# A change to a kernel

A Trainium2 kernel in raw Bass. Each change is traced through the code before it is run; then its result is given, and at the end why.

## The inputs

The reference program's inputs, by name, type and shape:

~~~text
x: float32 [8, 100, 256]
ctx_1024: float32 [8, 361, 256]
mask_Bx1x1xS2_bk0: bool [8, 1, 1, 361]
L0_xattn_Wq: float32 [256, 256]
L0_xattn_Wk: float32 [256, 256]
L0_xattn_Wv: float32 [256, 256]
L0_xattn_Wo: float32 [256, 256]
L0_xattn_rel_bias: float32 [16, 32]
L0_ffn_w_gate: float32 [768, 256]
L0_ffn_w_up: float32 [768, 256]
L0_ffn_w_down: float32 [256, 768]
~~~

## The kernel

This version passes the check below. Parts that the changes do not touch are left out, as marked.

~~~python
from contextlib import ExitStack
import numpy as np
import concourse.bass as bass
from concourse import mybir
ALU = mybir.AluOpType
ACT = mybir.ActivationFunctionType
AX = mybir.AxisListType
F32 = mybir.dt.float32
F32R = mybir.dt.float32r
BF16 = mybir.dt.bfloat16
I16 = mybir.dt.int16
U16 = mybir.dt.uint16
U8 = mybir.dt.uint8
RMAX = bass.bass_isa.ReduceOp.max
P = 128
B, TQ, TK, DM = 8, 100, 361, 256
H, DK = 16, 16
GH = 4
NG = H // GH
NI = B * NG
NH = NI * GH
KC = DM // P
NT = 3
KT = (TK + NT - 1) // NT
TKE = TK + TK % 2
TKP = NT * KT
HW = 4 * DK
PW = 2 * (HW + DK)
NTOK = B * TQ
HALF = NTOK // 2
FF = 768
FC = FF // P
WBLK = 32
NBLK = FC * DM // WBLK
NREL = TQ + TK - 1
NBUCKET = 32
MASKED = float(2.0 ** 100)
LN_EPS = 1e-5
PRODUCTS = [(0, 0), (0, 1), (1, 0)]
ACT_QMAX = 32767.0
W_QMAX = 7.0
MIN_SCALE = 1e-12
UBITS = 65536.0
ROUND = 1.5 * 2.0 ** 23
FAR_FROM = [8, 12, 16, 23, 32, 46, 64, 91]
def bucket_of(rel):
    dist = abs(rel)
    bucket = dist if dist < 8 else 7 + sum(dist >= d for d in FAR_FROM)
    return bucket + (NBUCKET // 2 if rel > 0 else 0)
def build(nc, x, ctxT, mask, wqT, wkT, wvT, woT, relT, w_gate, w_up, w_down, onehot, hmask, ident, out):
    rel_row = nc.dram_tensor("rel_row", [H, NREL], F32, kind="Internal")
    with ExitStack() as ctx:
        def sb(name, shape, dt=F32):
            return ctx.enter_context(nc.sbuf_tensor(name, shape, dt))
        def sem(name):
            return ctx.enter_context(nc.semaphore(name))
        bank = [ctx.enter_context(nc.psum_tensor(f"bank{n}", [P, 512], F32)) for n in range(8)]
# ... lines 58 to 64 left out
        region_x = sb("region_x", [P, B * DM])
        region_xT = sb("region_xT", [P, KC * NTOK])
        x_sb = sb("x_sb", [TQ, B, DM])
# ... lines 68 to 81 left out
        xn = region_x[0:TQ, :].rearrange("p (b d) -> p b d", b=B)
# ... lines 83 to 92 left out
        rsum = sb("rsum", [P, 2, TQ])
        attnT = region_xT[:].rearrange("p (s n) -> p s n", s=NI // 2)
        stats = sb("stats", [TQ, B, 6])
        mv = sb("mv", [TQ, B, 2])
        veps = sb("veps", [TQ, B])
        rstd = sb("rstd", [TQ, B])
        mhalf = sb("mhalf", [TQ, B])
        wmax = sb("wmax", [P, 3, NBLK])
        wscale = sb("wscale", [P, 3, NBLK])
        winv = sb("winv", [P, 3, NBLK])
        part = sb("part", [P, 5, 2 * FC])
        amax = sb("amax", [P, 5])
        gmax = sb("gmax", [P, 5])
        scl = sb("scl", [P, 5, 4])
        unit = sb("unit", [P, 2])
        wT = region_k[:, 0:6 * FC * DM].rearrange("p (m s n) -> p m s n", m=3, s=2)
        xq = region_q[:, 0:2 * KC * NTOK].rearrange("p (s k n) -> p s k n", s=2, k=KC)
        oq = [t[:, 0:FC * NTOK].rearrange("p (k n) -> p k n", k=FC) for t in (region_q, region_k)]
        gate, up = (t[:, 0:FC * NTOK].rearrange("p (c n) -> p c n", c=FC) for t in (region_ctx, region_bias))
        g_int, u_int = (region_v[:, m * FC * NTOK // 2:(m + 1) * FC * NTOK // 2].bitcast(I16).rearrange("p (c n) -> p c n", c=FC)
                        for m in range(2))
        s_int = region_ffw[:, 0:FC * NTOK // 2].bitcast(U16).rearrange("p (c n) -> p c n", c=FC)
        x_int = region_w[:, 0:KC * NTOK // 2].bitcast(I16).rearrange("p (c n) -> p c n", c=KC)
        loaded = {n: sem(f"loaded_{n}") for n in ("x", "wq", "wk", "wv", "wo", "const", "mask", "ffw")}
        ctx_loaded = [sem(f"ctx_loaded{b}") for b in range(B)]
        relrow_stored, bias_loaded, out_stored = sem("relrow_stored"), sem("bias_loaded"), sem("out_stored")
        dve_step, pool_step = sem("dve_step"), sem("pool_step")
        ln_var, ln_rstd, xn_done = sem("ln_var"), sem("ln_rstd"), sem("xn_done")
        winv_done, wdiv_done, wround_done, ffw_done = sem("winv_done"), sem("wdiv_done"), sem("wround_done"), sem("ffw_done")
        fill_done, mask_done = sem("fill_done"), sem("mask_done")
        pad_done = sem("pad_done")
        job_done, act_evac, dve_evac = sem("job_done"), sem("act_evac"), sem("dve_evac")
        qm_high, qm_low, bias_ready, v_ready = sem("qm_high"), sem("qm_low"), sem("bias_ready"), sem("v_ready")
        scores_ready, z_done, prob_ready, t_ready = sem("scores_ready"), sem("z_done"), sem("prob_ready"), sem("t_ready")
        pt_ready = sem("pt_ready")
        o_ready, rsum_done, attn_done = sem("o_ready"), sem("rsum_done"), sem("attn_done")
        wo_made, res_done = sem("wo_made"), sem("res_done")
        w_turned, w_high, w_low = sem("w_turned"), sem("w_high"), sem("w_low")
        x_turned, xint_act, xint_dve = sem("x_turned"), sem("xint_act"), sem("xint_dve")
        x_high, x_low = sem("x_high"), sem("x_low")
        amax_ready, gmax_ready, scale_ready = sem("amax_ready"), sem("gmax_ready"), sem("scale_ready")
        gu_made, gu_copied, gint_done = sem("gu_made"), sem("gu_copied"), sem("gint_done")
        sig_done, sint_done, h_done = sem("sig_done"), sem("sint_done"), sem("h_done")
        uint_done, hint_done, o_done = sem("uint_done"), sem("hint_done"), sem("o_done")
        oint_done, o_high, o_low = sem("oint_done"), sem("o_high"), sem("o_low")
        down_made, y_done = sem("down_made"), sem("y_done")
        XT_BEFORE, Q_BEFORE = 3, 4
        def of_batch(b):
            return [("k", b, m) for m in range(KC)] + [("v", b, t) for t in range(NT)]
        jobs = [("rel", 0, 0)]
        for b in range(B):
# ... lines 144 to 148 left out
        def on_dve(n):
            return jobs[n][0] in ("q", "k")
        def dve_after(n):
            return sum(on_dve(m) for m in range(n + 1))
        def bank_free(eng, n):
            if n >= 8:
                eng.wait_ge(act_evac, n - 7)
                if on_dve(n - 8):
                    eng.wait_ge(dve_evac, dve_after(n - 8))
        first_job, last_job = {}, {}
        for n, (kind, _, _) in enumerate(jobs):
            first_job.setdefault(kind, n)
            last_job[kind] = n
        half_used = jobs.index(("v", 3, NT - 1)) + 1
        WGROUPS = 9
        W_GATE, W_UP = 3, 6
        GROUPS = 4 * FC
        def group(r):
            return r // (2 * FC), r // FC % 2, r % FC
        FILLS = 7
        SCALES_AFTER, ROUND_AFTER = (2, 3, 4), (4, 5, 6)
        block = ctx.enter_context(nc.Block())
        @block.sync
        def _(sp):
            sp.dma_start(onehot_sb[:], onehot).then_inc(loaded["const"], 16)
            sp.dma_start(rel_sb[:], relT).then_inc(loaded["const"], 16)
            sp.dma_start(wk_sb, wkT.rearrange("(c p) m -> p c m", p=P)).then_inc(loaded["wk"], 16)
            for b in range(B):
                sp.dma_start(ctxT_sb[:, b], ctxT[:, b]).then_inc(ctx_loaded[b], 16)
            sp.wait_ge(act_evac, first_job["rel"] + 1)
            sp.dma_start(rel_row.ap(), relrow_sb[:]).then_inc(relrow_stored, 16)
            sp.wait_ge(relrow_stored, 16)
            window = bass.AP(rel_row, 0, [[1, TQ], [NREL, H], [1, TK]])
            sp.dma_start(bias_sb[:], window).then_inc(bias_loaded, 16)
            for c in range(B // 2):
                sp.wait_ge(y_done, 2 * c + 2)
                sp.dma_start(out[:, 2 * c:2 * c + 2, :], x_sb[:, 2 * c:2 * c + 2, :]).then_inc(out_stored, 16)
            sp.wait_ge(out_stored, 16 * (B // 2))
        def turned(c):
            return bank[c][:, 0:4 * TQ].rearrange("p (k n) -> p k n", k=KC)
        def of_tokens(t, c):
            return t[:, :, 2 * c * TQ:2 * (c + 1) * TQ]
        @block.gpsimd
        def _(pool):
            steps = [0]
            def link(ins):
                steps[0] += 1
                ins.then_inc(pool_step, 1)
                pool.wait_ge(pool_step, steps[0])
            pool.dma_start(mask_u8, mask.rearrange("b n -> (b n)").partition_broadcast(TQ)).then_inc(loaded["mask"], 16)
            nc.gpsimd.memset(mhalf[:], -0.5).then_inc(fill_done, 1)
            nc.gpsimd.memset(kst[:, :, TK:].bitcast(F32), 0.0).then_inc(fill_done, 1)
            nc.gpsimd.memset(amax[:], 0.0).then_inc(fill_done, 1)
            def rsqrt_of_var(n):
                pool.wait_ge(ln_var, n)
                link(nc.gpsimd.tensor_scalar(veps[:], mv[:, :, 1], LN_EPS, None, ALU.add))
                nc.gpsimd.tensor_tensor(rstd[:], veps[:], mhalf[:], ALU.pow).then_inc(ln_rstd, 1)
            rsqrt_of_var(1)
            pool.wait_ge(loaded["mask"], 16)
            nc.gpsimd.tensor_scalar(mask_add[:].rearrange("p b n -> p (b n)"), mask_u8, -1.0, MASKED,
                                    ALU.add, ALU.mult).then_inc(mask_done, 1)
            def prepare(b, g, i):
                u = g % 2
                pool.wait_ge(loaded["const"], 64)
                if not (isinstance(i, int) and i < 2):
                    pool.wait_ge(scores_ready, i * GH - GH)
                nc.gpsimd.tensor_tensor(
                    qm[:, u, 0], qh[:, bass.ds(i, 1), :].bitcast(F32).to_broadcast([P, GH, TQ]),
                    hmask_sb[:].unsqueeze(2).to_broadcast([P, GH, TQ]), ALU.mult).then_inc(qm_high, 1)
                for h in (0, GH // 2):
                    taken = i * GH - 2 * GH + h + GH // 2
                    if not isinstance(i, int):
                        taken = pool.to_reg(taken)
                    pool.wait_ge(mask_done, 1)
                    if not (isinstance(i, int) and i < 2):
                        pool.wait_ge(z_done, taken)
                    nc.gpsimd.tensor_tensor(
                        mbias[:, u, h:h + GH // 2], bias_sb[:, g * GH + h:g * GH + h + GH // 2, :],
                        mask_add[:, bass.ds(b, 1), :].to_broadcast([TQ, GH // 2, TK]), ALU.add).then_inc(bias_ready, 1)
            def blocks(m):
                return ffw[:, m, :].rearrange("p (n k) -> p n k", k=WBLK)
            for m in range(3):
                pool.wait_ge(winv_done, m + 1)
                nc.gpsimd.tensor_tensor(blocks(m), blocks(m), winv[:, m, :].unsqueeze(2).to_broadcast([P, NBLK, WBLK]),
                                        ALU.mult).then_inc(wdiv_done, 1)
            for m in range(3):
                pool.wait_ge(wround_done, m + 1)
                nc.gpsimd.tensor_tensor(blocks(m), blocks(m), wscale[:, m, :].unsqueeze(2).to_broadcast([P, NBLK, WBLK]),
                                        ALU.mult).then_inc(ffw_done, 1)
            pool.wait_ge(job_done, last_job["xT"] + 1)
            pairs = v_st[:].rearrange("p u t a w -> p (u t a) w")
            for at, n, value in ((0, 2 * DK, 0.0), (2 * DK, DK, 1.0), (3 * DK, HW, 0.0), (HW + 3 * DK, DK, 1.0)):
                nc.gpsimd.memset(pairs[:, :, at:at + n], value).then_inc(fill_done, 1)
            pool.wait_ge(act_evac, last_job["q"] + 1)
            pool.wait_ge(dve_evac, dve_after(last_job["q"]))
            pool.wait_ge(bias_loaded, 16)
            pool.wait_ge(job_done, half_used)
            for g in range(NG):
                prepare(0, g, g)
            with nc.gpsimd.Fori(1, B) as b:
                for g in range(NG):
                    prepare(b, g, b * NG + g)
            rsqrt_of_var(2)
            def over_partitions(n):
                pool.wait_ge(amax_ready, n + 1)
                nc.gpsimd.partition_all_reduce(gmax[:, n:n + 1], amax[:, n:n + 1], P, RMAX).then_inc(gmax_ready, 1)
            for n in range(5):
                over_partitions(n)
        @block.tensor
        def _(pe):
            pe.wait_ge(loaded["const"], 64)
            for n, (kind, a, c) in enumerate(jobs):
                bk = bank[n % 8]
                bank_free(pe, n)
                if kind == "rel":
                    mm = nc.tensor.matmul(bk[0:H, 0:NREL], rel_sb[:], onehot_sb[:], start=True, stop=True)
                elif kind == "xT":
                    pe.wait_ge(xn_done, a + 1)
                    for j in range(2):
                        for k in range(KC):
# ... lines 269 to 307 left out
            def weigh(p, j):
# ... lines 309 to 312 left out
                if j % GH == 0:
                    pe.wait_ge(v_ready, i + 1)
                    if not (isinstance(i, int) and i < 2):
                        pe.wait_ge(attn_done, i - 1)
                for t in range(NT):
                    mm = nc.tensor.matmul(o, v_st[:, u, t, pair, second * HW:(second + 1) * HW],
# ... lines 319 to 349 left out
            weigh(NI // 2 - 1, 7)
            def turn_weights(r):
                m, c = r // 3, r % 3
                bk = bank[4 + r % 4]
                if r >= 4:
                    pe.wait_ge(w_low, r - 3)
                for j in range(4):
                    n = 4 * c + j
                    at = (n % FC) * DM + (n // FC) * P if m < 2 else (n % KC) * FF + (n // KC) * P
                    mm = nc.tensor.transpose(bk[:, j * P:(j + 1) * P], ffw[:, m, at:at + P], ident_sb[:])
                mm.then_inc(w_turned, 1)
# ... lines 361 to 363 left out
            turn_weights(0)
            turn_weights(1)
            pe.wait_ge(loaded["wo"], 16)
            for c in range(B // 2):
                pe.wait_ge(attn_done, 2 * NG * (c + 1))
                for j in range(2):
                    for k in range(KC):
                        mm = nc.tensor.matmul(bank[c][0:TQ, j * DM:(j + 1) * DM], attnT[:, (2 * c + j) * KC + k, :],
                                              wo_sb[:, k, :], start=(k == 0), stop=(k == KC - 1))
                mm.then_inc(wo_made, 1)
            for r in range(2, 6):
                turn_weights(r)
            for c in range(B // 2):
                pe.wait_ge(res_done, c + 1)
                pe.wait_ge(xn_done, B // 2 + c + 1)
                for j in range(2):
                    for k in range(KC):
                        mm = nc.tensor.transpose(bank[c][:, (2 * k + j) * TQ:(2 * k + j + 1) * TQ],
                                                 xn[:, 2 * c + j, k * P:(k + 1) * P], ident_sb[0:TQ, 0:TQ])
                mm.then_inc(x_turned, 1)
            for r in range(6, WGROUPS):
# ... lines 385 to 400 left out
            def down(b, k, ws, xs):
                first, final = (k == 0 and (ws, xs) == PRODUCTS[0]), (k == FC - 1 and (ws, xs) == (0, 1))
                return nc.tensor.matmul(bank[b][0:TQ, 0:DM], oq[xs][:, k, b * TQ:(b + 1) * TQ],
                                        wT[:, 2, ws, k * DM:(k + 1) * DM], start=first, stop=final)
# ... lines 405 to 419 left out
        def _(act):
            act.dma_start(x_sb[:], x).then_inc(loaded["x"], 16)
            act.dma_start(ident_sb[:], ident).then_inc(loaded["const"], 16)
            act.dma_start(hmask_sb[:], hmask).then_inc(loaded["const"], 16)
            act.dma_start(wv_sb[:], wvT.rearrange("(c p) m -> p c m", p=P)).then_inc(loaded["wv"], 16)
            act.dma_start(wq_sb, wqT.rearrange("(c p) g m -> p c g m", p=P)).then_inc(loaded["wq"], 16)
            act.dma_start(ffw[:, 0, :].rearrange("p (c i) -> p c i", c=FC),
                          w_gate.rearrange("(c p) i -> p c i", p=P)).then_inc(loaded["ffw"], 16)
            act.dma_start(ffw[:, 1, :].rearrange("p (c i) -> p c i", c=FC),
                          w_up.rearrange("(c p) i -> p c i", p=P)).then_inc(loaded["ffw"], 16)
            act.dma_start(ffw[:, 2, :].rearrange("p (c i) -> p c i", c=KC),
                          w_down.rearrange("(c p) i -> p c i", p=P)).then_inc(loaded["ffw"], 16)
            act.dma_start(wo_sb[:], woT.rearrange("(c p) m -> p c m", p=P)).then_inc(loaded["wo"], 16)
            for n, (kind, a, c) in enumerate(jobs):
                bk = bank[n % 8]
                act.wait_ge(job_done, n + 1)
                if kind == "rel":
                    ins = nc.scalar.copy(relrow_sb[:], bk[0:H, 0:NREL])
# ... lines 438 to 447 left out
                else:
                    if n == first_job["v"]:
                        act.wait_ge(mask_done, 1)
                    ins = nc.scalar.copy(v_sb[:, a * NG:(a + 1) * NG, c],
                                         bk[0:KT, 0:DM].rearrange("p (g h d) -> p g h d", g=NG, h=GH))
                ins.then_inc(act_evac, 1)
            def stage_values(i, u):
                if not (isinstance(i, int) and i < 2):
                    act.wait_ge(o_ready, i * GH - GH)
                nc.scalar.copy(v_st[:, u].rearrange("p t a (c w) -> p (t a) c w", c=2)[:, :, :, 0:DK],
                               v_sb[:, bass.ds(i, 1)].rearrange("p i t (a c) d -> p (i t a) c d", c=2)).then_inc(v_ready, 1)
            def exponent(p, j, m):
                act.wait_ge(z_done, m + 1)
                nc.scalar.activation(prob[:, j % 4, 0:TK], prob[:, j % 4, 0:TK], ACT.Exp, bias=nmax[:, j % 4:j % 4 + 1],
                                     scale=-1.0).then_inc(prob_ready, 1)
            def two_steps(p, last):
                for j in range(8):
                    n = p * 8 + j
                    if not (last and j == 7):
                        exponent(p, (j + 1) % 8, n + 1)
                    act.wait_ge(t_ready, n + 1)
                    if not (isinstance(n, int) and n < 4):
                        act.wait_ge(o_ready, n - 3)
                    nc.scalar.copy(pT[:, j % 4, :], bank[4 + j % 2][0:KT, 0:NT * TQ]).then_inc(pt_ready, 1)
                    if j == 1:
                        stage_values(p * 2 + 1, 1)
                    if j == 5 and not last:
                        stage_values(p * 2 + 2, 0)
            act.wait_ge(fill_done, FILLS)
            act.wait_ge(act_evac, len(jobs))
            stage_values(0, 0)
            exponent(0, 0, 0)
# ... lines 480 to 483 left out
            def weights_high(r):
                act.wait_ge(w_turned, r + 1)
                nc.scalar.copy(wT[:, r // 3, 0, r % 3 * 512:(r % 3 + 1) * 512], bank[4 + r % 4][:]).then_inc(w_high, 1)
            for r in range(6):
                weights_high(r)
            act.wait_ge(scale_ready, 1)
            for c in range(B // 4):
                act.wait_ge(x_turned, c + 1)
                nc.scalar.activation(of_tokens(x_int, c), turned(c), ACT.Copy, scale=scl[:, 0, 2:3]).then_inc(xint_act, 1)
            for c in range(B // 2):
                if c < B // 4:
                    act.wait_ge(xint_act, c + 1)
                else:
                    act.wait_ge(xint_dve, c - B // 4 + 1)
                nc.scalar.copy(of_tokens(xq[:, 0], c), of_tokens(x_int, c)).then_inc(x_high, 1)
            for r in range(6, WGROUPS):
                weights_high(r)
            def copy_group(r):
                m, hf, fc = group(r)
                act.wait_ge(gu_made, r + 1)
                nc.scalar.copy((gate, up)[m][:, fc, hf * HALF:(hf + 1) * HALF], bank[r % 8][:, 0:HALF]).then_inc(gu_copied, 1)
            for r in range(2 * FC + 2):
                copy_group(r)
            act.wait_ge(scale_ready, 2)
            for fc in range(FC):
                act.wait_ge(gint_done, fc + 1)
                nc.scalar.activation(gate[:, fc, :], g_int[:, fc, :], ACT.Sigmoid, scale=scl[:, 1, 1:2]).then_inc(sig_done, 1)
                if fc < FC - 1:
                    copy_group(2 * FC + 2 + 2 * fc)
                act.wait_ge(sig_done, fc + 1)
                nc.scalar.activation(s_int[:, fc, :], gate[:, fc, :], ACT.Copy, scale=UBITS).then_inc(sint_done, 1)
                if fc < FC - 1:
                    copy_group(2 * FC + 3 + 2 * fc)
            act.wait_ge(scale_ready, 3)
            for fc in range(FC):
                nc.scalar.activation(u_int[:, fc, :], up[:, fc, :], ACT.Copy, scale=scl[:, 2, 3:4]).then_inc(uint_done, 1)
                if fc > 0:
                    act.wait_ge(scale_ready, 4)
                    nc.scalar.activation(g_int[:, fc, :], gate[:, fc, :], ACT.Copy, scale=scl[:, 3, 3:4]).then_inc(hint_done, 1)
        @block.vector
        def _(dve):
            steps = [0]
            def link(ins):
                steps[0] += 1
                ins.then_inc(dve_step, 1)
                dve.wait_ge(dve_step, steps[0])
            def variance():
                for b in range(B):
                    ins = nc.vector.bn_aggr(mv[:, b, :], stats[:, b, :])
                ins.then_inc(ln_var, 1)
            def normalize_tokens(b):
                ins = nc.vector.tensor_scalar(xn[:, b, :], x_sb[:, b, :], mv[:, b, 0:1], rstd[:, b:b + 1],
                                              ALU.subtract, ALU.mult)
                if b % 2 == 1:
                    ins.then_inc(xn_done, 1)
            def weight_scales(m):
                link(nc.vector.tensor_reduce(wmax[:, m, :], ffw[:, m, :].rearrange("p (n k) -> p n k", k=WBLK), AX.X, ALU.max,
                                             apply_absolute_value=True))
                link(nc.vector.tensor_scalar(wscale[:, m, :], wmax[:, m, :], 1.0 / W_QMAX, MIN_SCALE, ALU.mult, ALU.max))
                nc.vector.reciprocal(winv[:, m, :], wscale[:, m, :]).then_inc(winv_done, 1)
            def round_weights(m):
                dve.wait_ge(wdiv_done, m + 1)
                link(nc.vector.tensor_scalar(ffw[:, m, :], ffw[:, m, :], ROUND, -ROUND, ALU.add, ALU.add))
                nc.vector.tensor_scalar(ffw[:, m, :], ffw[:, m, :], W_QMAX, -W_QMAX - 1.0, ALU.min, ALU.max).then_inc(wround_done, 1)
            dve.wait_ge(loaded["x"], 16)
            for b in range(B):
                ins = nc.vector.bn_stats(stats[:, b, :], x_sb[:, b, :])
            link(ins)
            variance()
            for n, (kind, a, c) in enumerate(jobs):
                if not on_dve(n):
                    continue
                bk = bank[n % 8]
                dve.wait_ge(act_evac, n + 1)
                if kind == "q":
                    part_of = [t[:].rearrange("p (b g) q -> p b g q", g=NG)[:, c * B // 2:(c + 1) * B // 2, a, :] for t in (qh, ql)]
                    ins = nc.vector.tensor_tensor(part_of[1], bk[:, 0:HALF].rearrange("p (b q) -> p b q", q=TQ),
                                                  part_of[0].bitcast(F32), ALU.subtract)
                else:
                    lo, hi = kst[64:P, a * NG + 2 * c, 0:TK], kst[0:64, a * NG + 2 * c, 0:TK]
                    nc.vector.tensor_tensor(lo, bk[0:64, 0:TK], hi.bitcast(F32), ALU.subtract)
                    lo, hi = kst[0:64, a * NG + 2 * c + 1, 0:TK], kst[64:P, a * NG + 2 * c + 1, 0:TK]
                    ins = nc.vector.tensor_tensor(lo, bk[64:P, 0:TK], hi.bitcast(F32), ALU.subtract)
                ins.then_inc(dve_evac, 1)
                if (kind, c) == ("k", KC - 1):
                    if a == 0:
                        dve.wait_ge(ln_rstd, 1)
                        for b in range(B):
                            normalize_tokens(b)
                    if a in SCALES_AFTER:
                        dve.wait_ge(loaded["ffw"], 48)
                        weight_scales(SCALES_AFTER.index(a))
                    if a in ROUND_AFTER:
                        round_weights(ROUND_AFTER.index(a))
            def mask_low(i, u):
                if not (isinstance(i, int) and i < 2):
                    dve.wait_ge(scores_ready, i * GH - GH)
                for h in range(GH):
                    ins = nc.vector.tensor_scalar(qm[:, u, 1, h, :], ql[:, bass.ds(i, 1), :].rearrange("p a n -> p (a n)").bitcast(F32),
                                                  hmask_sb[:, h:h + 1], None, ALU.mult)
                ins.then_inc(qm_low, 1)
            def biased(j, m, i):
                if j % 2 == 0:
                    dve.wait_ge(bias_ready, i * 2 + j % GH // 2 + 1)
                if not (isinstance(m, int) and m < 4):
                    dve.wait_ge(t_ready, m - 3)
                made = m + 1 if isinstance(m, int) else dve.to_reg(m + 1)
                dve.wait_ge(pad_done, 1)
                dve.wait_ge(scores_ready, made)
                nc.vector.tensor_tensor_reduce(
                    out=prob[:, j % 4, 0:TK], in0=bank[j % 4][0:TQ, 0:TK], in1=mbias[:, (j // GH) % 2, j % GH, :],
                    scale=-1.0, scalar=3.0e38, op0=ALU.add, op1=ALU.min,
                    accum_out=nmax[:, j % 4:j % 4 + 1]).then_inc(z_done, 1)
            def invert_sums(i, u):
                dve.wait_ge(o_ready, i * GH + GH)
                o = bank[6 + u]
                nc.vector.reciprocal(rsum[:, u, :], o[:, 0:TQ]).then_inc(rsum_done, 1)
            def normalize(i, u, s):
                o = bank[6 + u]
                dve.wait_ge(rsum_done, i + 1)
                for pair in range(2):
                    values, sums = pair * HW, pair * HW + 2 * DK
                    rows = (2 * u + pair) * 2 * DK
                    ins = nc.vector.tensor_tensor(
                        attnT[rows:rows + 2 * DK, bass.ds(s, 1), :].rearrange("p a n -> p (a n)"), o[values:values + 2 * DK, 0:TQ],
                        rsum[sums:sums + 2 * DK, u, :], ALU.mult)
                ins.then_inc(attn_done, 1)
            def two_steps(p, last):
                for j in range(8):
                    if not (last and j + 2 >= 8):
                        biased((j + 2) % 8, p * 8 + j + 2, p * 2 + (j + 2) // GH)
                    if j % GH == 1 and not last:
                        mask_low(p * 2 + 2 + j // GH, j // GH)
                    if j % GH >= 2 and not (isinstance(p, int) and p == 0 and j < GH):
                        if j % GH == 2:
                            invert_sums(p * 2 + j // GH - 1, 1 - j // GH)
                        else:
                            normalize(p * 2 + j // GH - 1, 1 - j // GH, p + j // GH - 1)
# ... lines 622 to 629 left out
            with nc.vector.Fori(1, NI // 2 - 1) as p:
                two_steps(p, False)
            two_steps(NI // 2 - 1, True)
            invert_sums(NI - 1, 1)
            normalize(NI - 1, 1, NI // 2 - 1)
            def weights_low(r):
                dve.wait_ge(w_high, r + 1)
                wcols = slice(r % 3 * 512, (r % 3 + 1) * 512)
                nc.vector.tensor_tensor(wT[:, r // 3, 1, wcols], bank[4 + r % 4][:], wT[:, r // 3, 0, wcols].bitcast(F32),
                                        ALU.subtract).then_inc(w_low, 1)
            weights_low(0)
            weights_low(1)
            for c in range(B // 2):
                dve.wait_ge(wo_made, c + 1)
                pair = x_sb[:, 2 * c:2 * c + 2, :]
                nc.vector.tensor_tensor(pair, bank[c][0:TQ, :].rearrange("p (j d) -> p j d", j=2), pair,
                                        ALU.add).then_inc(res_done, 1)
                dve.wait_ge(res_done, c + 1)
                for b in (2 * c, 2 * c + 1):
                    ins = nc.vector.bn_stats(stats[:, b, :], x_sb[:, b, :])
            link(ins)
            variance()
            weights_low(2)
            weights_low(3)
            dve.wait_ge(ln_rstd, 2)
            for c in range(B // 2 + 1):
                if c < B // 2:
                    normalize_tokens(2 * c)
                    normalize_tokens(2 * c + 1)
                if c > 0:
                    dve.wait_ge(xn_done, B // 2 + c)
                    ins = nc.vector.tensor_reduce(part[0:TQ, 0, c - 1:c], xn[:, 2 * c - 2:2 * c, :], AX.XY, ALU.max,
                                                  apply_absolute_value=True)
            link(ins)
            nc.vector.tensor_reduce(amax[0:TQ, 0:1], part[0:TQ, 0, 0:B // 2], AX.X, ALU.max).then_inc(amax_ready, 1)
            weights_low(4)
            def scale_of(n, s_in):
                t, s, inv, f = (scl[:, n, c:c + 1] for c in range(4))
                dve.wait_ge(gmax_ready, n + 1)
                if s_in is None:
                    link(nc.vector.tensor_scalar(s, gmax[:, n:n + 1], 1.0 / ACT_QMAX, MIN_SCALE, ALU.mult, ALU.max))
                    nc.vector.reciprocal(inv, s).then_inc(scale_ready, 1)
                    return
                link(nc.vector.tensor_scalar(t, gmax[:, n:n + 1], s_in, 1.0 / ACT_QMAX, ALU.mult, ALU.mult))
                link(nc.vector.tensor_scalar(s, t, MIN_SCALE, None, ALU.max))
                link(nc.vector.reciprocal(inv, s))
                link(nc.vector.tensor_tensor(f, inv, s_in, ALU.mult))
                dve.sem_inc(scale_ready, 1)
            scale_of(0, None)
            dve.wait_ge(scale_ready, 1)
            for c in range(B // 4, B // 2):
                dve.wait_ge(x_turned, c + 1)
                nc.vector.tensor_scalar(of_tokens(x_int, c), turned(c), scl[:, 0, 2:3], None, ALU.mult).then_inc(xint_dve, 1)
            for c in range(B // 2):
                dve.wait_ge(x_high, c + 1)
                nc.vector.tensor_tensor(of_tokens(xq[:, 1], c), of_tokens(x_int, c), of_tokens(xq[:, 0], c).bitcast(F32),
                                        ALU.subtract).then_inc(x_low, 1)
            for r in range(5, WGROUPS):
                weights_low(r)
            def largest_of_group(r):
                m, hf, fc = group(r)
                dve.wait_ge(gu_copied, r + 1)
                return nc.vector.tensor_reduce(part[:, 1 + m, hf * FC + fc:hf * FC + fc + 1],
                                               (gate, up)[m][:, fc, hf * HALF:(hf + 1) * HALF],
                                               AX.X, ALU.max, apply_absolute_value=True)
            def largest(n, pieces, ins):
                link(ins)
                nc.vector.tensor_reduce(amax[:, n:n + 1], part[:, n, 0:pieces], AX.X, ALU.max).then_inc(amax_ready, 1)
            for r in range(2 * FC):
                ins = largest_of_group(r)
            largest(1, 2 * FC, ins)
            scale_of(1, scl[:, 0, 1:2])
            for fc in range(FC):
                nc.vector.tensor_scalar(g_int[:, fc, :], gate[:, fc, :], scl[:, 1, 3:4], None, ALU.mult).then_inc(gint_done, 1)
            link(nc.vector.tensor_scalar(unit[:, 0:1], scl[:, 1, 1:2], 1.0 / UBITS, None, ALU.mult))
            largest_of_group(2 * FC)
            ins = largest_of_group(2 * FC + 1)
            for fc in range(FC + 1):
                if fc < FC:
                    dve.wait_ge(sint_done, fc + 1)
                    nc.vector.tensor_tensor(gate[:, fc, :], g_int[:, fc, :], s_int[:, fc, :], ALU.mult).then_inc(h_done, 1)
                if fc < FC - 1:
                    largest_of_group(2 * FC + 2 + 2 * fc)
                    ins = largest_of_group(2 * FC + 3 + 2 * fc)
                elif fc == FC - 1:
                    largest(2, 2 * FC, ins)
                if fc > 0:
                    dve.wait_ge(h_done, fc)
                    gated_max = nc.vector.tensor_reduce(part[:, 3, fc - 1:fc], gate[:, fc - 1, :], AX.X, ALU.max,
                                                        apply_absolute_value=True)
            largest(3, FC, gated_max)
            scale_of(2, scl[:, 0, 1:2])
            scale_of(3, unit[:, 0:1])
            link(nc.vector.tensor_scalar(g_int[:, 0, :], gate[:, 0, :], scl[:, 3, 3:4], None, ALU.mult))
            for fc in range(FC + 1):
                if fc < FC:
                    dve.wait_ge(uint_done, fc + 1)
                    if fc > 0:
                        dve.wait_ge(hint_done, fc)
                    nc.vector.tensor_tensor(up[:, fc, :], g_int[:, fc, :], u_int[:, fc, :], ALU.mult).then_inc(o_done, 1)
                if fc > 0:
                    dve.wait_ge(o_done, fc)
                    ins = nc.vector.tensor_reduce(part[:, 4, fc - 1:fc], up[:, fc - 1, :], AX.X, ALU.max,
                                                  apply_absolute_value=True)
            link(nc.vector.tensor_tensor(unit[:, 1:2], scl[:, 3, 1:2], scl[:, 2, 1:2], ALU.mult))
            largest(4, FC, ins)
            scale_of(4, unit[:, 1:2])
            for fc in range(FC):
                nc.vector.tensor_scalar(g_int[:, fc, :], up[:, fc, :], scl[:, 4, 3:4], None, ALU.mult).then_inc(oint_done, 1)
                dve.wait_ge(oint_done, fc + 1)
                nc.vector.tensor_copy(oq[0][:, fc, :], g_int[:, fc, :]).then_inc(o_high, 1)
                dve.wait_ge(o_high, fc + 1)
                nc.vector.tensor_tensor(oq[1][:, fc, :], g_int[:, fc, :], oq[0][:, fc, :].bitcast(F32), ALU.subtract).then_inc(o_low, 1)
            for b in range(B):
                dve.wait_ge(down_made, b + 1)
                nc.vector.scalar_tensor_tensor(out=x_sb[:, b, :], in0=bank[b][0:TQ, 0:DM], scalar=scl[0:TQ, 4, 1:2],
                                               in1=x_sb[:, b, :], op0=ALU.mult, op1=ALU.add).then_inc(y_done, 1)
def kernel(x, ctx_1024, mask_Bx1x1xS2_bk0, L0_xattn_Wq, L0_xattn_Wk, L0_xattn_Wv, L0_xattn_Wo, L0_xattn_rel_bias,
           L0_ffn_w_gate, L0_ffn_w_up, L0_ffn_w_down):
# ... lines 749 to 775 left out
    for name, a in layout.items():
        a = np.ascontiguousarray(a)
        arrays[f"in_{name}"] = a
        args.append(nc.dram_tensor(f"in_{name}", a.shape, mybir.dt.from_np(a.dtype), kind="ExternalInput").ap())
    out = nc.dram_tensor("out_y", (TQ, B, DM), F32, kind="ExternalOutput").ap()
# ... lines 781 to 784 left out
~~~

## The check

Each version is built for the chip and then run in the instruction-level simulator with its race detector on. The run must end, and the outputs must be finite and agree with the reference within bounds. A version can fail by a data race, a semaphore race, a deadlock, NaN or inf, wrong values, a read of memory that it has not written, or a refusal by the build. The simulator fills memory that was never written with NaN and refuses most reads of bytes that still belong to an earlier tile. The race detector takes semaphore waits and drains, with what follows from them, as order. Queue order serves between TensorE's matmuls and transposes, except in the row-tile case below; on another engine it does not order a compute instruction's write after an earlier compute instruction's read, whatever the distance. It also counts as data races, when nothing orders them, two engines on one PSUM bank and 32-partition quadrant, reads included; two matmuls from different row tiles of one tiling mode into one bank and quadrant; and two Pool instructions in which different Q7 cores both read or both write the same 16 partitions, the cores being counted from each operand's start partition. A wait on an engine's compute instruction covers its earlier compute instructions. Most reads of SBUF or PSUM bytes last written under another tensor's name are refused, padding included.

## Change 1, to the kernel above

~~~diff
--- before.py
+++ after.py
@@ -96,6 +96,7 @@
         mv = sb("mv", [TQ, B, 2])
         veps = sb("veps", [TQ, B])
         rstd = sb("rstd", [TQ, B])
+        negmean = sb("negmean", [TQ, B])
         mhalf = sb("mhalf", [TQ, B])
         wmax = sb("wmax", [P, 3, NBLK])
         wscale = sb("wscale", [P, 3, NBLK])
@@ -111,13 +112,14 @@
         gate, up = (t[:, 0:FC * NTOK].rearrange("p (c n) -> p c n", c=FC) for t in (region_ctx, region_bias))
         g_int, u_int = (region_v[:, m * FC * NTOK // 2:(m + 1) * FC * NTOK // 2].bitcast(I16).rearrange("p (c n) -> p c n", c=FC)
                         for m in range(2))
+        factors = region_x[:, 0:2 * NTOK].rearrange("p (m n) -> p m n", m=2)
         s_int = region_ffw[:, 0:FC * NTOK // 2].bitcast(U16).rearrange("p (c n) -> p c n", c=FC)
         x_int = region_w[:, 0:KC * NTOK // 2].bitcast(I16).rearrange("p (c n) -> p c n", c=KC)
         loaded = {n: sem(f"loaded_{n}") for n in ("x", "wq", "wk", "wv", "wo", "const", "mask", "ffw")}
         ctx_loaded = [sem(f"ctx_loaded{b}") for b in range(B)]
         relrow_stored, bias_loaded, out_stored = sem("relrow_stored"), sem("bias_loaded"), sem("out_stored")
         dve_step, pool_step = sem("dve_step"), sem("pool_step")
-        ln_var, ln_rstd, xn_done = sem("ln_var"), sem("ln_rstd"), sem("xn_done")
+        ln_var, xn_done = sem("ln_var"), sem("xn_done")
         winv_done, wdiv_done, wround_done, ffw_done = sem("winv_done"), sem("wdiv_done"), sem("wround_done"), sem("ffw_done")
         fill_done, mask_done = sem("fill_done"), sem("mask_done")
         pad_done = sem("pad_done")
@@ -132,7 +134,7 @@
         x_high, x_low = sem("x_high"), sem("x_low")
         amax_ready, gmax_ready, scale_ready = sem("amax_ready"), sem("gmax_ready"), sem("scale_ready")
         gu_made, gu_copied, gint_done = sem("gu_made"), sem("gu_copied"), sem("gint_done")
-        sig_done, sint_done, h_done = sem("sig_done"), sem("sint_done"), sem("h_done")
+        sig_done, sint_done, h_pool, h_dve = sem("sig_done"), sem("sint_done"), sem("h_pool"), sem("h_dve")
         uint_done, hint_done, o_done = sem("uint_done"), sem("hint_done"), sem("o_done")
         oint_done, o_high, o_low = sem("oint_done"), sem("o_high"), sem("o_low")
         down_made, y_done = sem("down_made"), sem("y_done")
@@ -163,6 +165,7 @@
         WGROUPS = 9
         W_GATE, W_UP = 3, 6
         GROUPS = 4 * FC
+        ON_POOL = 4
         def group(r):
             return r // (2 * FC), r // FC % 2, r % FC
         FILLS = 7
@@ -199,11 +202,18 @@
             nc.gpsimd.memset(mhalf[:], -0.5).then_inc(fill_done, 1)
             nc.gpsimd.memset(kst[:, :, TK:].bitcast(F32), 0.0).then_inc(fill_done, 1)
             nc.gpsimd.memset(amax[:], 0.0).then_inc(fill_done, 1)
-            def rsqrt_of_var(n):
+            def normalize_tokens(c, n):
+                bs = slice(2 * c, 2 * c + 2)
                 pool.wait_ge(ln_var, n)
-                link(nc.gpsimd.tensor_scalar(veps[:], mv[:, :, 1], LN_EPS, None, ALU.add))
-                nc.gpsimd.tensor_tensor(rstd[:], veps[:], mhalf[:], ALU.pow).then_inc(ln_rstd, 1)
-            rsqrt_of_var(1)
+                nc.gpsimd.tensor_scalar(negmean[:, bs], mv[:, bs, 0], -1.0, None, ALU.mult)
+                link(nc.gpsimd.tensor_scalar(veps[:, bs], mv[:, bs, 1], LN_EPS, None, ALU.add))
+                link(nc.gpsimd.tensor_tensor(rstd[:, bs], veps[:, bs], mhalf[:, bs], ALU.pow))
+                for b in (2 * c, 2 * c + 1):
+                    ins = nc.gpsimd.tensor_scalar(xn[:, b, :], x_sb[:, b, :], negmean[:, b:b + 1], rstd[:, b:b + 1],
+                                                  ALU.add, ALU.mult)
+                ins.then_inc(xn_done, 1)
+            for c in range(B // 2):
+                normalize_tokens(c, c + 1)
             pool.wait_ge(loaded["mask"], 16)
             nc.gpsimd.tensor_scalar(mask_add[:].rearrange("p b n -> p (b n)"), mask_u8, -1.0, MASKED,
                                     ALU.add, ALU.mult).then_inc(mask_done, 1)
@@ -248,12 +258,23 @@
             with nc.gpsimd.Fori(1, B) as b:
                 for g in range(NG):
                     prepare(b, g, b * NG + g)
-            rsqrt_of_var(2)
+            for c in range(B // 2):
+                normalize_tokens(c, B // 2 + c + 1)
             def over_partitions(n):
                 pool.wait_ge(amax_ready, n + 1)
                 nc.gpsimd.partition_all_reduce(gmax[:, n:n + 1], amax[:, n:n + 1], P, RMAX).then_inc(gmax_ready, 1)
-            for n in range(5):
-                over_partitions(n)
+            over_partitions(0)
+            over_partitions(1)
+            for fc in range(ON_POOL):
+                pool.wait_ge(sint_done, fc + 1)
+                nc.gpsimd.tensor_copy(factors[:, 0, :], g_int[:, fc, :])
+                link(nc.gpsimd.tensor_copy(factors[:, 1, :], s_int[:, fc, :]))
+                link(nc.gpsimd.tensor_tensor(gate[:, fc, :], factors[:, 0, :], factors[:, 1, :], ALU.mult))
+                pool.sem_inc(h_pool, 1)
+                if fc == ON_POOL - 2:
+                    over_partitions(2)
+            over_partitions(3)
+            over_partitions(4)
         @block.tensor
         def _(pe):
             pe.wait_ge(loaded["const"], 64)
@@ -371,8 +392,11 @@
                         mm = nc.tensor.matmul(bank[c][0:TQ, j * DM:(j + 1) * DM], attnT[:, (2 * c + j) * KC + k, :],
                                               wo_sb[:, k, :], start=(k == 0), stop=(k == KC - 1))
                 mm.then_inc(wo_made, 1)
-            for r in range(2, 6):
-                turn_weights(r)
+                if c > 0:
+                    if c == 1:
+                        pe.wait_ge(attn_done, NI)
+                    turn_weights(c + 1)
+            turn_weights(5)
             for c in range(B // 2):
                 pe.wait_ge(res_done, c + 1)
                 pe.wait_ge(xn_done, B // 2 + c + 1)
@@ -510,14 +534,15 @@
                 nc.scalar.activation(gate[:, fc, :], g_int[:, fc, :], ACT.Sigmoid, scale=scl[:, 1, 1:2]).then_inc(sig_done, 1)
                 if fc < FC - 1:
                     copy_group(2 * FC + 2 + 2 * fc)
-                act.wait_ge(sig_done, fc + 1)
-                nc.scalar.activation(s_int[:, fc, :], gate[:, fc, :], ACT.Copy, scale=UBITS).then_inc(sint_done, 1)
+                if fc < ON_POOL:
+                    act.wait_ge(sig_done, fc + 1)
+                    nc.scalar.activation(s_int[:, fc, :], gate[:, fc, :], ACT.Copy, scale=UBITS).then_inc(sint_done, 1)
                 if fc < FC - 1:
                     copy_group(2 * FC + 3 + 2 * fc)
             act.wait_ge(scale_ready, 3)
             for fc in range(FC):
                 nc.scalar.activation(u_int[:, fc, :], up[:, fc, :], ACT.Copy, scale=scl[:, 2, 3:4]).then_inc(uint_done, 1)
-                if fc > 0:
+                if fc % 3 > 0:
                     act.wait_ge(scale_ready, 4)
                     nc.scalar.activation(g_int[:, fc, :], gate[:, fc, :], ACT.Copy, scale=scl[:, 3, 3:4]).then_inc(hint_done, 1)
         @block.vector
@@ -527,15 +552,13 @@
                 steps[0] += 1
                 ins.then_inc(dve_step, 1)
                 dve.wait_ge(dve_step, steps[0])
-            def variance():
-                for b in range(B):
+            def variance(c):
+                for b in (2 * c, 2 * c + 1):
+                    ins = nc.vector.bn_stats(stats[:, b, :], x_sb[:, b, :])
+                link(ins)
+                for b in (2 * c, 2 * c + 1):
                     ins = nc.vector.bn_aggr(mv[:, b, :], stats[:, b, :])
                 ins.then_inc(ln_var, 1)
-            def normalize_tokens(b):
-                ins = nc.vector.tensor_scalar(xn[:, b, :], x_sb[:, b, :], mv[:, b, 0:1], rstd[:, b:b + 1],
-                                              ALU.subtract, ALU.mult)
-                if b % 2 == 1:
-                    ins.then_inc(xn_done, 1)
             def weight_scales(m):
                 link(nc.vector.tensor_reduce(wmax[:, m, :], ffw[:, m, :].rearrange("p (n k) -> p n k", k=WBLK), AX.X, ALU.max,
                                              apply_absolute_value=True))
@@ -546,10 +569,8 @@
                 link(nc.vector.tensor_scalar(ffw[:, m, :], ffw[:, m, :], ROUND, -ROUND, ALU.add, ALU.add))
                 nc.vector.tensor_scalar(ffw[:, m, :], ffw[:, m, :], W_QMAX, -W_QMAX - 1.0, ALU.min, ALU.max).then_inc(wround_done, 1)
             dve.wait_ge(loaded["x"], 16)
-            for b in range(B):
-                ins = nc.vector.bn_stats(stats[:, b, :], x_sb[:, b, :])
-            link(ins)
-            variance()
+            for c in range(B // 2):
+                variance(c)
             for n, (kind, a, c) in enumerate(jobs):
                 if not on_dve(n):
                     continue
@@ -566,10 +587,6 @@
                     ins = nc.vector.tensor_tensor(lo, bk[64:P, 0:TK], hi.bitcast(F32), ALU.subtract)
                 ins.then_inc(dve_evac, 1)
                 if (kind, c) == ("k", KC - 1):
-                    if a == 0:
-                        dve.wait_ge(ln_rstd, 1)
-                        for b in range(B):
-                            normalize_tokens(b)
                     if a in SCALES_AFTER:
                         dve.wait_ge(loaded["ffw"], 48)
                         weight_scales(SCALES_AFTER.index(a))
@@ -637,6 +654,10 @@
                 wcols = slice(r % 3 * 512, (r % 3 + 1) * 512)
                 nc.vector.tensor_tensor(wT[:, r // 3, 1, wcols], bank[4 + r % 4][:], wT[:, r // 3, 0, wcols].bitcast(F32),
                                         ALU.subtract).then_inc(w_low, 1)
+            def largest_tokens(c):
+                dve.wait_ge(xn_done, B // 2 + c + 1)
+                return nc.vector.tensor_reduce(part[0:TQ, 0, c:c + 1], xn[:, 2 * c:2 * c + 2, :], AX.XY, ALU.max,
+                                               apply_absolute_value=True)
             weights_low(0)
             weights_low(1)
             for c in range(B // 2):
@@ -645,24 +666,13 @@
                 nc.vector.tensor_tensor(pair, bank[c][0:TQ, :].rearrange("p (j d) -> p j d", j=2), pair,
                                         ALU.add).then_inc(res_done, 1)
                 dve.wait_ge(res_done, c + 1)
-                for b in (2 * c, 2 * c + 1):
-                    ins = nc.vector.bn_stats(stats[:, b, :], x_sb[:, b, :])
-            link(ins)
-            variance()
-            weights_low(2)
-            weights_low(3)
-            dve.wait_ge(ln_rstd, 2)
-            for c in range(B // 2 + 1):
-                if c < B // 2:
-                    normalize_tokens(2 * c)
-                    normalize_tokens(2 * c + 1)
+                variance(c)
                 if c > 0:
-                    dve.wait_ge(xn_done, B // 2 + c)
-                    ins = nc.vector.tensor_reduce(part[0:TQ, 0, c - 1:c], xn[:, 2 * c - 2:2 * c, :], AX.XY, ALU.max,
-                                                  apply_absolute_value=True)
+                    largest_tokens(c - 1)
+                    weights_low(c + 1)
+            ins = largest_tokens(B // 2 - 1)
             link(ins)
             nc.vector.tensor_reduce(amax[0:TQ, 0:1], part[0:TQ, 0, 0:B // 2], AX.X, ALU.max).then_inc(amax_ready, 1)
-            weights_low(4)
             def scale_of(n, s_in):
                 t, s, inv, f = (scl[:, n, c:c + 1] for c in range(4))
                 dve.wait_ge(gmax_ready, n + 1)
@@ -702,30 +712,35 @@
             for fc in range(FC):
                 nc.vector.tensor_scalar(g_int[:, fc, :], gate[:, fc, :], scl[:, 1, 3:4], None, ALU.mult).then_inc(gint_done, 1)
             link(nc.vector.tensor_scalar(unit[:, 0:1], scl[:, 1, 1:2], 1.0 / UBITS, None, ALU.mult))
-            largest_of_group(2 * FC)
-            ins = largest_of_group(2 * FC + 1)
-            for fc in range(FC + 1):
-                if fc < FC:
-                    dve.wait_ge(sint_done, fc + 1)
-                    nc.vector.tensor_tensor(gate[:, fc, :], g_int[:, fc, :], s_int[:, fc, :], ALU.mult).then_inc(h_done, 1)
-                if fc < FC - 1:
-                    largest_of_group(2 * FC + 2 + 2 * fc)
-                    ins = largest_of_group(2 * FC + 3 + 2 * fc)
-                elif fc == FC - 1:
-                    largest(2, 2 * FC, ins)
-                if fc > 0:
-                    dve.wait_ge(h_done, fc)
-                    gated_max = nc.vector.tensor_reduce(part[:, 3, fc - 1:fc], gate[:, fc - 1, :], AX.X, ALU.max,
-                                                        apply_absolute_value=True)
-            largest(3, FC, gated_max)
+            def largest_gated(fc):
+                dve.wait_ge(h_pool if fc < ON_POOL else h_dve, fc + 1 if fc < ON_POOL else fc - ON_POOL + 1)
+                return nc.vector.tensor_reduce(part[:, 3, fc:fc + 1], gate[:, fc, :], AX.X, ALU.max, apply_absolute_value=True)
+            def gate_times_sigmoid(fc):
+                dve.wait_ge(sig_done, fc + 1)
+                link(nc.vector.tensor_scalar(s_int[:, fc, :], gate[:, fc, :], UBITS, None, ALU.mult))
+                nc.vector.tensor_tensor(gate[:, fc, :], g_int[:, fc, :], s_int[:, fc, :], ALU.mult).then_inc(h_dve, 1)
+            for fc in range(FC):
+                largest_of_group(2 * FC + 2 * fc)
+                ins = largest_of_group(2 * FC + 2 * fc + 1)
+                if fc >= FC // 2 and fc < FC - 1:
+                    largest_gated(fc - FC // 2)
+            largest(2, 2 * FC, ins)
+            gate_times_sigmoid(4)
+            largest_gated(2)
+            largest_gated(4)
             scale_of(2, scl[:, 0, 1:2])
+            gate_times_sigmoid(5)
+            largest_gated(3)
+            largest(3, FC, largest_gated(5))
             scale_of(3, unit[:, 0:1])
             link(nc.vector.tensor_scalar(g_int[:, 0, :], gate[:, 0, :], scl[:, 3, 3:4], None, ALU.mult))
             for fc in range(FC + 1):
                 if fc < FC:
                     dve.wait_ge(uint_done, fc + 1)
-                    if fc > 0:
-                        dve.wait_ge(hint_done, fc)
+                    if fc == 3:
+                        link(nc.vector.tensor_scalar(g_int[:, fc, :], gate[:, fc, :], scl[:, 3, 3:4], None, ALU.mult))
+                    elif fc > 0:
+                        dve.wait_ge(hint_done, fc - fc // 3)
                     nc.vector.tensor_tensor(up[:, fc, :], g_int[:, fc, :], u_int[:, fc, :], ALU.mult).then_inc(o_done, 1)
                 if fc > 0:
                     dve.wait_ge(o_done, fc)
~~~

### Trace

1. Hunks in order.
 - `negmean` [TQ, B] is added; `factors` is a view of `region_x` columns 0 to 1600.
 - `ln_rstd` goes; `h_done` splits into `h_pool` and `h_dve`; `ON_POOL = 4`.
 - Pool gets `normalize_tokens` per pair (`negmean`, `veps`, `rstd`, `xn`), in both phases.
 - Pool does gate times sigmoid for fc 0 to 3 through `factors`; `over_partitions(2)` moves inside that loop.
 - PE interleaves `turn_weights(2..4)` with the wo products (banks 6, 7, 4).
 - ACT makes `s_int` only for fc < 4 and `g_int` only for fc 1, 2, 4, 5.
 - DVE: `variance(c)` per pair; its normalizations go; `largest_tokens`, `weights_low` move; `largest_gated`, `gate_times_sigmoid`, and `g_int[:, 3]` are added.

2. Layernorm counts. Phase one increments `ln_var` to 1..4 and Pool waits for `c + 1` = 1..4. Phase two gives 5..8 against `B // 2 + c + 1` = 5..8. `xn_done` rises 1..4, then 5..8; PE waits `a + 1` and `B // 2 + c + 1`, unchanged. DVE alone raises the first and Pool alone the second, so no mixed increments.

3. Is any Pool operand read before it has landed? The `negmean` write has no increment, but the linked `veps` instruction follows and its wait covers earlier ones, including the memset of `mhalf`. The `pow` is linked before `xn` reads `rstd`. The Trainium skill (GPSIMD Engine Reference) warns that consecutive Pool instructions are no barrier between cores; here every operand starts at partition 0, and the dependent ones are also linked. `xn_done` on odd b covers even b.

4. Reuse of `mv`, `stats`, `rstd`, `negmean` in phase two. DVE's phase two follows jobs that need xT, and PE's xT waited for `xn_done`, so Pool's phase-one reads of `mv` and `x_sb` are complete. Within phase two the pairs are disjoint slices: Pool reads pair c while DVE writes pair c + 1. `bn_stats` runs behind `res_done`, then `link`, then `bn_aggr`. Closed.

5. Does Pool's earlier phase-one write of `xn` land on a live tenant of `region_x`? Formerly DVE wrote it after the first k jobs; now only `ln_var` precedes it. The tensor declarations in lines 68 to 81 are left out, so an early tenant such as `onehot_sb` cannot be excluded. `mask_u8` appears elsewhere: the old first write had no wait on `mask_done`, while the v copy into `v_sb` has one. No printed line shows a conflict; this stays a residual doubt. In phase two the write needs `ln_var` 5, which follows `wo_made` 1, behind all attention work in PE's queue.

6. PE banks. `turn_weights(2)` uses bank 6 and (3) bank 7, the o banks. Could `normalize` still be reading? At c = 0, wo waits `attn_done` for only 8, but no turn is issued then. At c = 1, `pe.wait_ge(attn_done, NI)` waits for 32 = B*NG, after the last read of both banks. Turn 4 (bank 4) needs `w_low` 1 and turn 5 needs 2, both made before DVE's wo loop. Turns 6, 7, 8 need 3, 4, 5; DVE delivers 3, 4, 5 inside the loop at c = 1, 2, 3. ACT takes r in order 0..5.

7. Can that interleaving lock? DVE c = 1 needs `wo_made` 2, then `xn_done` 5 (Pool needs `ln_var` 5, given at c = 0), then `w_high` 3 (PE turn 2, right after wo 1; ACT waits only for `w_turned` 3). At c = 3 it needs `xn_done` 7 and `w_high` 5. The last `largest_tokens(3)` needs `xn_done` 8 from `ln_var` 8, already made. `part` columns 0..3 are finished by the following link. No cycle.

8. `factors` against `xn`. Columns 0..1600 of the 2048 fit. Last `xn` readers are PE transposes and DVE `largest_tokens`. Pool first writes after `sint_done` 1, behind `scale_ready` 2 and hence `gu_made` and `x_turned`. Both views carry the name `region_x`, and all 128 partitions are written before being read. The second copy's link covers the first; the product is linked before the next trip rewrites `factors`. `pool.sem_inc(h_pool, 1)` comes after that wait, so it is no early signal.

9. Gate ordering. Pool trips 0, 1, 3 wait `sint_done` 1, 2, 4; ACT's read of `gate` is then over, and DVE's maxima of it preceded `scale_ready` 2. For fc 4 and 5, DVE waits `sig_done` 5 and 6, links the `s_int` write, then multiplies into `gate`. `s_int` lies in `region_ffw`, whose last transposes precede `weights_low(8)`. Is the u16 output legal on DVE? It is in SBUF, so the 4-byte PSUM write rule does not bear. Products are the same fp32 values as before, assuming both engines' u16 conversions agree; the Trainium skill does not say how they round.

10. Deadlock in this part. DVE trips 0..5 take groups 12..23; at fc 3 and 4 they wait `h_pool` 1 and 2. ACT copies 12 and 13 first, then 14..23 between sigmoids, never waiting for Pool. `largest(2)` gives `amax_ready` 3. DVE waits `h_pool` 3, raised before Pool enters `over_partitions(2)` at fc = 2. `scale_of(2)` then needs `gmax_ready` 3, which Pool can give. Pool's fc 3 follows, `h_pool` 4 releases `largest_gated(3)`, and `amax_ready` 4 releases Pool. `h_dve` is awaited for 1 and 2.

11. `g_int` rewriting. DVE writes slice 0 and slice 3 after `h_pool` 4, so Pool's copies have read them and the gates are finished. ACT writes slices 1, 2, 4, 5 after `scale_ready` 4, which follows all DVE products through links. `hint_done` goes 1, 2, 3, 4 and `fc - fc // 3` gives 1, 2, 3, 4 for those slices. Slice 3 is linked before the product. `ACT` makes all six `u_int`, matching `uint_done`.

12. Leftovers. The removed `h_done` and `ln_rstd` have no printed use left. `FILLS` stays 7: three memsets plus four. Partly left-out lines of kernel, scores, two_steps and weigh are untouched. `negmean` adds 32 bytes per partition before padding.

13. No failure follows from the printed lines. The riskiest new accesses are turn 2 into bank 6, closed by `pe.wait_ge(attn_done, NI)`, and the product through `factors`, closed by the links and the late `sem_inc`. The doubt left is an unseen early tenant of `region_x`. The forecast is a pass.

Verdict before the run: it passes the check (chance of passing: 86 in 100).

### Result

The version passed the check.

## Why change 1 passed

A near version failed with a data race:

~~~text
PsumBankConflict: PSUM bank conflict (core 0): PE WRITE(bank6) and the earlier DVE READ(bank6) both use PSUM bank 6, partitions 0-31, and nothing orders them: the earlier instruction is DVE instruction #548 and engine PE is only synchronized with DVE instructions through #546.
Prior Instruction I-2145 : DVE TensorTensor wait:S[rsum_done]>=31 out=[dt.float32@region_xT_set+1500:[[1600, 32], [1, 100]]] in=[dt.float32@bank6_set:[[512, 32], [1, 100]], dt.float32@rsum_set+6400:[[200, 32], [1, 100]]] op=AluOpType.mult 
[cut]
~~~

From that version to this one:

~~~diff
--- before.py
+++ after.py
@@ -394,4 +394,6 @@
                 mm.then_inc(wo_made, 1)
                 if c > 0:
+                    if c == 1:
+                        pe.wait_ge(attn_done, NI)
                     turn_weights(c + 1)
             turn_weights(5)
~~~

The place most exposed is the move of `turn_weights(c + 1)` into the wo loop. `bk = bank[4 + r % 4]` puts r = 2 in bank 6 and r = 3 in bank 7, and these are the banks `o = bank[6 + u]` that `normalize` reads.

At c = 1 the loop's own wait is only `2 * NG * (c + 1)` = 16, while the last `normalize` raises `attn_done` to 32. In the kernel before the change, turns 2 to 5 stood after the whole loop, whose c = 3 wait was already 32. The added `pe.wait_ge(attn_done, NI)`, also 32, restores that order before turn 2. Queue order then carries it to turn 3.

The near version lacks just those two lines. Its message names a PE write to bank 6 against a DVE multiply that waits for `rsum_done` 31. That is i = 30, u = 0, slot s = 15 (offset 1500), in bank 6, beyond the DVE instructions PE was synchronized with.

The rule, two engines on one bank and quadrant with nothing ordering them, stands in the message. The Trainium skill (PSUM — Partial Sum Buffer) gives it too, as a hardware error with reads included.

The Pool half holds through `link` around `factors` and through `pool.sem_inc(h_pool, 1)` after the linked product.

The trace in hindsight. The forecast was right. Step 6 decided it: it set the loop's 8 at c = 0 against the need for all 32, and named the added wait that guards banks 6 and 7. The recount agrees: `w_low` 3, 4, 5 come at c = 1, 2, 3, groups 12 to 23 are read on DVE, and `hint_done` goes 1 to 4.

Step 5 rested on left-out lines for an early tenant of `region_x`; the pass settles that doubt for the simulator. Step 9 left the two engines' u16 conversion open; the pass shows only that the outputs stay within the bounds, and nothing about rounding on the chip.

To carry over. When a matmul or transpose that reuses a PSUM bank is moved earlier into a loop with growing wait counts, compute the count reached at its new trip and check it against the last read of that bank by another engine.
